# A change to a kernel

A Trainium2 kernel in Tile for eight cores. Each change is traced through the code before it is run; then its result is given, and at the end why.

## The inputs

From the reference program:

~~~python
kernel_name = 'mk_conv_attn_hybrid_d2_conv_nchw256_r2_53d833'
~~~

The reference program's inputs, by name, type and shape, before any split over the cores:

~~~text
x: bfloat16 [4, 128, 32, 32]
L0_conv_theta_w: bfloat16 [64, 128]
L0_conv_phi_w: bfloat16 [64, 128]
L0_conv_proj_w: bfloat16 [128, 128]
L1_attn_Wk: bfloat16 [128, 128]
L1_attn_bk: bfloat16 [128]
L1_attn_Wq: bfloat16 [128, 128]
L1_attn_bq: bfloat16 [128]
L1_attn_Wv: bfloat16 [128, 128]
L1_attn_bv: bfloat16 [128]
L1_ffn_Wg: bfloat16 [128, 8]
L1_ffn_bg: bfloat16 [8]
L1_ffn_W1: bfloat16 [8, 128, 512]
L1_ffn_b1: bfloat16 [8, 512]
L1_ffn_W2: bfloat16 [8, 512, 128]
L1_ffn_b2: bfloat16 [8, 128]
~~~

## The kernel

This version passes the check below.

~~~python
import contextlib
import numpy as np
from concourse import bass, mybir
from concourse.libnrt import get_dma_mask_from_physical, logical_to_physical_core_id
from concourse.replica_groups import get_hbm_peer
from concourse.masks import make_identity
F32 = mybir.dt.float32
BF = mybir.dt.bfloat16
U32 = mybir.dt.uint32
ACTF = mybir.ActivationFunctionType
OP = mybir.AluOpType
ET = mybir.EngineType
GROUPS = [list(range(8))]
RLO, RHI = 1e-25, 1e20
def input_shard_spec():
    return {"x": (("core_a", "core_b"), None, None, None)}
def kernel(tc, ins, outs):
    nc = tc.nc
    out = outs[0]
    x = ins["x"]
    E, H = 8, 512
    sc = float(1.0 / np.sqrt(128.0))
    with (
        tc.sbuf_pool(name="const", bufs=1) as cp,
        tc.sbuf_pool(name="work", bufs=4) as wp,
        tc.psum_pool(name="big", bufs=2) as pbig,
        tc.psum_pool(name="acc", bufs=2) as pacc,
        tc.psum_pool(name="misc", bufs=2) as pm,
    ):
        stack = contextlib.ExitStack()
        thw = cp.tile([64, 128], BF, name="thw")
        phw = cp.tile([64, 128], BF, name="phw")
        pjw = cp.tile([128, 128], BF, name="pjw")
        xf = cp.tile([128, 1024], BF, name="xf")
        xq = cp.tile([128, 514], BF, name="xq")
        xall = cp.tile([128, 8, 514], BF, name="xall")
        nhalf = cp.tile([128, 4], F32, name="nhalf")
        ones1 = cp.tile([128, 128], BF, name="ones1")
        bad = cp.tile([1, 1], mybir.dt.int32, name="bad")
        wqk = cp.tile([128, 2, 128], BF, name="wqk")
        wv = cp.tile([128, 128], BF, name="wv")
        bq = cp.tile([128, 1], BF, name="bq")
        bvb = cp.tile([128, 128], BF, name="bvb")
        w1 = cp.tile([128, E, H], BF, name="w1")
        w1b = cp.tile([128, E, H], BF, name="w1b")
        w1p = cp.tile([128, E, H], BF, name="w1p")
        w2 = cp.tile([128, E, 4, 128], BF, name="w2")
        wg = cp.tile([128, E], BF, name="wg")
        wgb = cp.tile([128, E], BF, name="wgb")
        wgp = cp.tile([128, E], BF, name="wgp")
        b2 = cp.tile([128, 128], BF, name="b2")
        ident = cp.tile([128, 128], BF, name="ident")
        warm = cp.tile([128, 512], BF, name="warm")
        eps = cp.tile([128, 1], F32, name="eps")
        iota8 = cp.tile([128, 8], F32, name="iota8")
        V0 = cp.tile([128, 8, 130], BF, name="V0")
        mine = cp.tile([128, 4, 258], BF, name="mine")
        theirs = cp.tile([128, 4, 258], BF, name="theirs")
        CH = [(0, 3), (3, 4)]
        everys = [cp.tile([128, 8, (b - a) * 128], BF, name=f"every{n}") for n, (a, b) in enumerate(CH)]
        nc.gpsimd.memset(b2[:], 0.0)
        nc.sync.dma_start(out=xf[:], in_=x.rearrange("b c h w -> (b c) (h w)"))
        nc.scalar.dma_start(out=phw[:], in_=ins["L0_conv_phi_w"][:, :])
        nc.sync.dma_start(out=thw[:], in_=ins["L0_conv_theta_w"][:, :])
        nc.scalar.dma_start(out=wqk[:, 0, :], in_=ins["L1_attn_Wq"][:, :])
        nc.scalar.preload_act_table_set("natural_log_exp_and_others")
        nc.sync.dma_start(out=pjw[:], in_=ins["L0_conv_proj_w"][:, :])
        nc.sync.dma_start(out=wqk[:, 1, :], in_=ins["L1_attn_Wk"][:, :])
        nc.sync.dma_start(out=bq[:], in_=ins["L1_attn_bq"].rearrange("(p o) -> p o", o=1))
        nc.sync.dma_start(out=wv[:], in_=ins["L1_attn_Wv"][:, :])
        nc.sync.dma_start(out=bvb[:], in_=ins["L1_attn_bv"].rearrange("(o d) -> o d", o=1).to_broadcast([128, 128]))
        w1d = ins["L1_ffn_W1"]
        nc.sync.dma_start(out=w1[:], in_=w1d.rearrange("e d h -> d e h"))
        nc.sync.dma_start(out=w1b[:], in_=w1d[:, 127:128, :].rearrange("e o h -> o e h").to_broadcast([128, E, H]))
        nc.sync.dma_start(out=w1p[127:128, :, :], in_=ins["L1_ffn_b1"].rearrange("(o e) h -> o e h", o=1))
        nc.sync.dma_start(out=wgp[127:128, :], in_=ins["L1_ffn_bg"].rearrange("(o e) -> o e", o=1))
        nc.sync.dma_start(out=wg[:], in_=ins["L1_ffn_Wg"][:, :])
        nc.sync.dma_start(out=wgb[:], in_=ins["L1_ffn_Wg"][127:128, :].to_broadcast([128, E]))
        nc.sync.dma_start(out=w2[:], in_=ins["L1_ffn_W2"].rearrange("e (p k) d -> p e k d", k=4))
        nc.sync.dma_start(out=b2[0:8, :], in_=ins["L1_ffn_b2"][:, :])
        xl2 = cp.tile([128, 4, 128], BF, name="xl2")
        nc.vector.memset(warm[:], 0.0)
        make_identity(nc, ident[:])
        nc.vector.memset(eps[:], 1e-5)
        nc.vector.memset(ones1[:], 1.0)
        nc.vector.memset(nhalf[:], -0.5)
        nc.vector.memset(V0[:, :, 128:130], 1.0)
        nc.vector.memset(mine[:, :, 256:258], 1.0)
        nc.gpsimd.iota(iota8[:], pattern=[[1, 8]], base=0, channel_multiplier=0, allow_small_or_imprecise_dtypes=True)
        nc.gpsimd.memset(xl2[:, :, 127:128], 1.0)
        def mm(o, l, r, start=True, stop=True):
            nc.tensor.matmul(o, l, r, start=start, stop=stop, skip_group_check=True)
        def acopy(o, i):
            nc.scalar.activation(out=o, in_=i, func=ACTF.Copy)
        vcopy = nc.vector.tensor_copy
        def mtile():
            return pm.tile([128, 512], F32, name="m")
        def big():
            return pbig.tile([128, 1024], F32, name="big")
        def pad(n):
            ps = big()
            for _ in range(n):
                mm(ps[:, 0:512], warm[:, 0:128], warm[:])
        def r3(ap, a):
            return ap.rearrange("p (a b) -> p a b", a=a)
        def fallback():
            kx = cp.tile([128, 8, 128], BF, name="f_k")
            kv1 = cp.tile([128, 8, 130], BF, name="f_v")
            fv0 = cp.tile([128, 8, 130], BF, name="f_v0")
            fb_ = cp.tile([128, 8, 128], F32, name="f_t1b")
            xb = cp.tile([128, 1024], BF, name="f_xb")
            pr = cp.tile([128, 1024], BF, name="f_p")
            pt = cp.tile([128, 8, 128], BF, name="f_pt")
            gq = cp.tile([128, 128], BF, name="f_g")
            xs = cp.tile([128, 128], BF, name="f_xs")
            xsT = cp.tile([128, 128], BF, name="f_xsT")
            ft = cp.tile([128, 128], F32, name="f_t")
            fx = cp.tile([128, 128], BF, name="f_x")
            fxT = cp.tile([128, 128], BF, name="f_xT")
            mx = cp.tile([128, 1], F32, name="f_mx")
            fl = cp.tile([128, 1], F32, name="f_l")
            fst = cp.tile([128, 6], F32, name="f_st")
            fmv = cp.tile([128, 2], F32, name="f_mv")
            frs = cp.tile([128, 1], F32, name="f_rs")
            fm8 = cp.tile([128, 8], F32, name="f_m8")
            fix = cp.tile([128, 8], U32, name="f_ix")
            fif = cp.tile([128, 8], F32, name="f_if")
            fp = cp.tile([128, 2], F32, name="f_pp")
            fw = cp.tile([128, 2, 8], F32, name="f_w")
            fwb = cp.tile([128, 8], BF, name="f_wb")
            fwT = cp.tile([8, 128], BF, name="f_wT")
            fh = cp.tile([128, 4, 128], BF, name="f_h")
            fo = cp.tile([128, 1024], BF, name="f_o")
            nc.vector.memset(fv0[:, :, 128:130], 1.0)
            nc.vector.memset(kv1[:, :, 128:130], 1.0)
            def attend(q, keys, vals, scale):
                ps = big()
                for h in range(2):
                    mm(ps[:, h * 512 : h * 512 + 512], q, keys[h])
                nc.vector.tensor_reduce(out=mx[:], in_=ps[:], axis=mybir.AxisListType.X, op=OP.max)
                nc.vector.tensor_scalar(out=mx[:], in0=mx[:], scalar1=-scale, scalar2=None, op0=OP.mult)
                nc.scalar.activation(out=pr[:], in_=ps[:], func=ACTF.Exp, scale=scale, bias=mx[:])
                for h in range(2):
                    pq = mtile()
                    for t in range(4):
                        o = (h * 4 + t) * 128
                        mm(pq[:, t * 128 : t * 128 + 128], pr[:, o : o + 128], ident[:])
                    vcopy(pt[:, h * 4 : h * 4 + 4, :], r3(pq[:], 4))
                po = pacc.tile([128, 512], F32, name="acc")
                for t in range(8):
                    mm(po[:, 0:129], pt[:, t, :], vals[:, t, 0:129], start=(t == 0), stop=(t == 7))
                nc.vector.reciprocal(out=fl[:], in_=po[:, 128:129])
                return po
            def norm(w):
                nc.vector.bn_stats(out=fst[:], in_=ft[:])
                nc.vector.bn_aggr(out=fmv[:], in_=fst[:])
                nc.scalar.activation(out=frs[:], in_=fmv[:, 1:2], func=ACTF.Ln, bias=eps[:])
                nc.scalar.activation(out=frs[:], in_=frs[:], func=ACTF.Exp, scale=-0.5)
                nc.vector.tensor_scalar(
                    out=fx[:, 0:w], in0=ft[:, 0:w], scalar1=fmv[:, 0:1], scalar2=frs[:], op0=OP.subtract, op1=OP.mult
                )
                if w == 127:
                    nc.vector.memset(fx[:, 127:128], 1.0)
                ps = mtile()
                mm(ps[:, 0:128], fx[:], ident[:])
                return ps
            with tc.For_i(0, 4, 1) as b:
                for hh in range(2):
                    vcopy(xb[:, hh * 512 : hh * 512 + 512], xall[:, bass.ds(b * 2 + hh, 1), 0:512])
                for h in range(2):
                    ps = mtile()
                    for t in range(4):
                        o = (h * 4 + t) * 128
                        mm(ps[:, t * 128 : t * 128 + 128], xb[:, o : o + 128], pjT[:])
                    vcopy(fv0[:, h * 4 : h * 4 + 4, 0:128], r3(ps[:], 4))
                with tc.For_i(0, 8, 1) as i:
                    vcopy(xs[:], xb[:, bass.ds(i * 128, 128)])
                    ps = mtile()
                    mm(ps[:, 0:128], Mt[:], xs[:])
                    vcopy(gq[:], ps[:, 0:128])
                    po = attend(gq[:], [xb[:, 0:512], xb[:, 512:1024]], fv0, 0.125)
                    ps = mtile()
                    mm(ps[:, 0:128], xs[:], ident[:])
                    vcopy(ft[:], ps[:, 0:128])
                    nc.vector.scalar_tensor_tensor(
                        out=ft[:], in0=po[:, 0:128], scalar=fl[:], in1=ft[:], op0=OP.mult, op1=OP.add
                    )
                    nc.vector.tensor_tensor(out=fb_[:, bass.ds(i, 1), :], in0=ft[:], in1=bvb[:], op=OP.add)
                    ps = norm(128)
                    vcopy(fxT[:], ps[:, 0:128])
                    vcopy(kx[:, bass.ds(i, 1), :], fxT[:])
                    ps = mtile()
                    mm(ps[:, 0:128], fxT[:], wv[:])
                    vcopy(kv1[:, bass.ds(i, 1), 0:128], ps[:, 0:128])
                with tc.For_i(0, 8, 1) as i:
                    vcopy(xs[:], kx[:, bass.ds(i, 1), :])
                    ps = mtile()
                    mm(ps[:, 0:128], AT[:], xs[:])
                    nc.vector.tensor_scalar(out=gq[:], in0=ps[:, 0:128], scalar1=gb[:], scalar2=None, op0=OP.add)
                    po = attend(gq[:], [kx[:, 0:4, :], kx[:, 4:8, :]], kv1, sc)
                    vcopy(ft[:], fb_[:, bass.ds(i, 1), :])
                    nc.vector.scalar_tensor_tensor(
                        out=ft[:], in0=po[:, 0:128], scalar=fl[:], in1=ft[:], op0=OP.mult, op1=OP.add
                    )
                    ps = norm(127)
                    vcopy(fxT[:], ps[:, 0:128])
                    lg = mtile()
                    mm(lg[:, 0:8], fxT[:], wgp[:])
                    nc.vector.max(out=fm8[:], in_=lg[:, 0:8])
                    nc.vector.max_index(out=fix[:], in_max=fm8[:], in_values=lg[:, 0:8])
                    vcopy(fif[:], fix[:])
                    nc.vector.tensor_tensor(out=fp[:, 0:1], in0=fm8[:, 0:1], in1=fm8[:, 1:2], op=OP.subtract)
                    nc.scalar.activation(out=fp[:, 0:1], in_=fp[:, 0:1], func=ACTF.Tanh, scale=0.5)
                    nc.vector.tensor_scalar(
                        out=fp[:, 1:2], in0=fp[:, 0:1], scalar1=-0.5, scalar2=0.5, op0=OP.mult, op1=OP.add
                    )
                    nc.vector.tensor_scalar(
                        out=fp[:, 0:1], in0=fp[:, 0:1], scalar1=0.5, scalar2=0.5, op0=OP.mult, op1=OP.add
                    )
                    for n in range(2):
                        nc.vector.tensor_scalar(
                            out=fw[:, n, :], in0=iota8[:], scalar1=fif[:, n : n + 1], scalar2=fp[:, n : n + 1],
                            op0=OP.is_equal, op1=OP.mult,
                        )
                    nc.vector.tensor_tensor(out=fw[:, 0, :], in0=fw[:, 0, :], in1=fw[:, 1, :], op=OP.add)
                    vcopy(fwb[:], fw[:, 0, :])
                    ps = mtile()
                    mm(ps[0:8, 0:128], fwb[:], ident[:])
                    vcopy(fwT[:], ps[0:8, 0:128])
                    for e in range(E):
                        ps = mtile()
                        for k in range(4):
                            mm(ps[:, k * 128 : k * 128 + 128], w1p[:, e, k:512:4], fxT[:])
                        nc.scalar.activation(out=fh[:], in_=r3(ps[:], 4), func=ACTF.Gelu)
                        py = pacc.tile([128, 512], F32, name="acc")
                        for k in range(4):
                            mm(py[:, 0:128], fh[:, k, :], w2[:, e, k, :], start=(k == 0), stop=(k == 3))
                        nc.vector.scalar_tensor_tensor(
                            out=ft[:], in0=py[:, 0:128], scalar=fw[:, 0, e : e + 1], in1=ft[:], op0=OP.mult, op1=OP.add
                        )
                    vcopy(fx[:], ft[:])
                    ps = mtile()
                    mm(ps[:, 0:128], b2[0:8, :], fwT[:], start=True, stop=False)
                    mm(ps[:, 0:128], fx[:], ident[:], start=False, stop=True)
                    vcopy(fo[:, bass.ds(i * 128, 128)], ps[:, 0:128])
                ob_ = out.rearrange("b c h w -> c b (h w)")
                for d0, s0, n in ((0, 0, 512), (640, 512, 384), (512, 896, 128)):
                    nc.sync.dma_start(out=ob_[:, bass.ds(b, 1), d0 : d0 + n], in_=fo[:, s0 : s0 + n])
        Mt = cp.tile([128, 128], BF, name="Mt")
        G0 = cp.tile([128, 512], BF, name="G0")
        pjT = cp.tile([128, 128], BF, name="pjT")
        xT = cp.tile([128, 4, 128], F32, name="xT")
        P0 = [cp.tile([128, 8, 128], BF, name=f"P0_{i}") for i in range(4)]
        rl = cp.tile([128, 8], F32, name="rl")
        mv1 = cp.tile([128, 4, 2], F32, name="mv1")
        mv2 = cp.tile([128, 4, 2], F32, name="mv2")
        rs1 = cp.tile([128, 4], F32, name="rs1")
        rs2 = cp.tile([128, 4], F32, name="rs2")
        lv2 = cp.tile([128, 4], F32, name="lv2")
        t1 = cp.tile([128, 4, 128], F32, name="t1")
        t1b = cp.tile([128, 4, 128], F32, name="t1b")
        t2 = cp.tile([128, 4, 128], F32, name="t2")
        xl1 = cp.tile([128, 4, 128], BF, name="xl1")
        G1 = cp.tile([128, 512], BF, name="G1")
        wT_ = cp.tile([128, 2, 128], BF, name="wqkT")
        AT = cp.tile([128, 128], BF, name="AT")
        gb = cp.tile([128, 1], F32, name="gb")
        P1 = cp.tile([128, 8, 512], BF, name="P1")
        xT2 = cp.tile([128, 4, 128], BF, name="xT2")
        st1 = cp.tile([128, 4, 6], F32, name="st1")
        st2 = cp.tile([128, 4, 6], F32, name="st2")
        wgt = cp.tile([128, 4, 8], F32, name="wgt")
        wb = cp.tile([128, 4, 128], BF, name="wb")
        nc.vector.memset(wb[:], 0.0)
        stack.enter_context(tc.manual_schedule(engines={ET.PE, ET.Activation, ET.DVE}))
        def rstd(mv, rs, a, b):
            lv = wp.tile([128, 4], F32, name="lv")
            nc.scalar.activation(out=lv[:, a:b], in_=mv[:, a:b, 1], func=ACTF.Ln, bias=eps[:])
            nc.scalar.activation(out=rs[:, a:b], in_=lv[:, a:b], func=ACTF.Exp, scale=-0.5)
        def normalize(t, mv, rs, dst, i, width):
            nc.vector.tensor_scalar(
                out=dst[:, i, 0:width], in0=t[:, i, 0:width], scalar1=mv[:, i, 0:1], scalar2=rs[:, i : i + 1],
                op0=OP.subtract, op1=OP.mult,
            )
        def recip(po, stage, i):
            c = stage * 4 + i
            nc.vector.reciprocal(out=rl[:, c : c + 1], in_=po[:, 128:129])
        def resid(po, stage, i, t_out, res):
            c = stage * 4 + i
            nc.vector.scalar_tensor_tensor(
                out=t_out[:, i, :], in0=po[:, 0:128], scalar=rl[:, c : c + 1], in1=res[:, i, :], op0=OP.mult, op1=OP.add
            )
        def stats(t, st, i):
            nc.vector.bn_stats(out=st[:, i, :], in_=t[:, i, :])
        def aggr(st, mv, i):
            nc.vector.bn_aggr(out=mv[:, i, :], in_=st[:, i, :])
        with tc.collective(replica_groups=GROUPS, shared_outs=[theirs[:]], sems=2) as cc:
            pid = nc.vector.partition_id()
            half = pid % 2
            for _ in range(6):
                ps = big()
                mm(ps[:, 0:512], warm[:, 0:128], warm[:])
            pMt = mtile()
            mm(pMt[:, 0:128], thw[:], phw[:])
            ps = big()
            mm(ps[:, 0:512], warm[:, 0:128], warm[:])
            vcopy(xq[:, 0:384], xf[:, bass.ds(half * 640, 384)])
            vcopy(Mt[:], pMt[:, 0:128])
            vcopy(xq[:, 384:512], xf[:, bass.ds(384 + half * 128, 128)])
            pG = mtile()
            mm(pG[:, 0:128], Mt[:], xq[:, 0:128])
            mm(pG[:, 128:512], Mt[:], xq[:, 128:512])
            vcopy(G0[:, 0:128], pG[:, 0:128])
            pPj = mtile()
            mm(pPj[:, 0:128], pjw[:], ident[:])
            vcopy(G0[:, 128:512], pG[:, 128:512])
            acopy(pjT[:], pPj[:, 0:128])
            def st0(i):
                ps = big()
                for t in range(8):
                    mm(ps[:, t * 128 : t * 128 + 128], xf[:, t * 128 : t * 128 + 128], G0[:, i * 128 : i * 128 + 128])
                nc.scalar.activation(out=P0[i][:], in_=r3(ps[:], 8), func=ACTF.Exp, scale=0.125)
            pos = {}
            def pv0(i):
                po = pacc.tile([128, 512], F32, name="acc")
                for t in range(8):
                    mm(po[:, 0:129], P0[i][:, t, :], V0[:, t, 0:129], start=(t == 0), stop=(t == 7))
                pos[i] = po
            def resid0(i):
                resid(pos[i], 0, i, t1, xT)
            def v0(j):
                ps = mtile()
                for i in range(4):
                    t = j * 4 + i
                    mm(ps[:, i * 128 : i * 128 + 128], xf[:, t * 128 : t * 128 + 128], pjT[:])
                vcopy(V0[:, j * 4 : j * 4 + 4, 0:128], r3(ps[:], 4))
            st0(0)
            v0(0)
            st0(1)
            v0(1)
            pX = mtile()
            for i in range(4):
                mm(pX[:, i * 128 : i * 128 + 128], xq[:, i * 128 : i * 128 + 128], ident[:])
            vcopy(xT[:], r3(pX[:], 4))
            st0(2)
            pv0(0)
            recip(pos[0], 0, 0)
            resid0(0)
            st0(3)
            pv0(1)
            stats(t1, st1, 0)
            aggr(st1, mv1, 0)
            recip(pos[1], 0, 1)
            ps = mtile()
            mm(ps[:, 0:128], wqk[:, 0, :], ident[:])
            mm(ps[:, 128:256], wqk[:, 1, :], ident[:])
            resid0(1)
            pv0(2)
            rstd(mv1, rs1, 0, 1)
            acopy(wT_[:], r3(ps[:, 0:256], 2))
            stats(t1, st1, 1)
            recip(pos[2], 0, 2)
            aggr(st1, mv1, 1)
            resid0(2)
            pv0(3)
            rstd(mv1, rs1, 1, 2)
            normalize(t1, mv1, rs1, xl1, 0, 128)
            stats(t1, st1, 2)
            recip(pos[3], 0, 3)
            ps = mtile()
            mm(ps[:, 0:128], wT_[:, 0, :], wT_[:, 1, :])
            mm(ps[:, 128:129], wT_[:, 1, :], bq[:])
            aggr(st1, mv1, 2)
            resid0(3)
            acopy(AT[:], ps[:, 0:128])
            acopy(gb[:], ps[:, 128:129])
            normalize(t1, mv1, rs1, xl1, 1, 128)
            stats(t1, st1, 3)
            aggr(st1, mv1, 3)
            def kv_a(i, cp_):
                ps = mtile()
                for u in range(2):
                    mm(ps[:, u * 128 : u * 128 + 128], xl1[:, i + u, :], ident[:])
                cp_(mine[:, i : i + 2, 0:128], r3(ps[:, 0:256], 2))
            def kv_b(i):
                ps = mtile()
                for u in range(2):
                    mm(ps[:, u * 128 : u * 128 + 128], mine[:, i + u, 0:128], wv[:])
                acopy(mine[:, i : i + 2, 128:256], r3(ps[:, 0:256], 2))
            def kv_g(i, g_dve):
                pg = pacc.tile([128, 512], F32, name="acc")
                mm(pg[:, 256:512], AT[:], mine[:, i : i + 2, 0:128])
                g = G1[:, i * 128 : i * 128 + 256]
                if g_dve:
                    nc.vector.tensor_scalar(out=g, in0=pg[:, 256:512], scalar1=gb[:], scalar2=None, op0=OP.add)
                else:
                    nc.scalar.activation(out=g, in_=pg[:, 256:512], func=ACTF.Identity, bias=gb[:])
            def exchange(a, b, sem, waits):
                for arm in tc.SwitchCoreId([ET.Pool], n=128):
                    peer = get_hbm_peer(arm.pa)
                    cc.remote_dma(
                        theirs[:, a:b, :], mine[:, a:b, :], remote_sem=cc.sems[sem],
                        pid=peer.peer_pid, routing_id=peer.peer_routing_id, dma_engine_mask=0xFFFF,
                    )
                    for wa, wb, ws in waits:
                        cc.wait_inc(cc.sems[ws], 16, acquire=[theirs[:, wa:wb, :]])
            kv_a(0, acopy)
            rstd(mv1, rs1, 2, 4)
            pad(1)
            kv_g(0, False)
            kv_b(0)
            exchange(0, 2, 0, [])
            pad(2)
            normalize(t1, mv1, rs1, xl1, 2, 128)
            normalize(t1, mv1, rs1, xl1, 3, 128)
            def kT(t):
                return (mine if t < 4 else theirs)[:, t % 4, 0:128]
            def vv(t):
                return (mine if t < 4 else theirs)[:, t % 4, 128:257]
            def s1(t0, q0, q1, nt=2):
                ps = big()
                n = (q1 - q0) * 128
                w = 1024 // nt
                for u in range(nt):
                    mm(ps[:, u * w : u * w + n], kT(t0 + u), G1[:, q0 * 128 : q1 * 128])
                nc.scalar.activation(
                    out=P1[:, t0 : t0 + nt, q0 * 128 : q1 * 128], in_=r3(ps[:], nt)[:, :, 0:n], func=ACTF.Exp, scale=sc
                )
            accs = []
            def pv1(q, ts):
                o = accs[0] if q == 0 else accs[1][:, (q - 1) * 160 : (q - 1) * 160 + 160]
                for t in ts:
                    mm(
                        o[:, 0:129], P1[:, t, q * 128 : q * 128 + 128], vv(t),
                        start=(t == 0 and q < 2), stop=(t == 7),
                    )
            def w1prime(e):
                nc.vector.tensor_tensor(out=w1p[0:127, e, :], in0=w1[0:127, e, :], in1=w1b[0:127, e, :], op=OP.subtract)
            kv_a(2, vcopy)
            s1(0, 0, 2)
            kv_g(2, True)
            kv_b(2)
            exchange(2, 4, 1, [(0, 2, 0), (2, 4, 1)])
            for i in range(4):
                nc.gpsimd.tensor_tensor(out=t1b[:, i, :], in0=t1[:, i, :], in1=bvb[:], op=OP.add)
            s1(0, 2, 4)
            s1(2, 0, 4)
            nc.vector.tensor_tensor(out=wgp[0:127, :], in0=wg[0:127, :], in1=wgb[0:127, :], op=OP.subtract)
            for e in range(6):
                w1prime(e)
            for q in range(2):
                accs.append(pacc.tile([128, 512], F32, name="acc"))
            s1(4, 0, 1, 4)
            pv1(0, range(0, 4))
            s1(4, 1, 4)
            pv1(0, range(4, 8))
            s1(6, 1, 4)
            for q in (1, 2, 3):
                pv1(q, range(0, 6))
            for q in (1, 2, 3):
                pv1(q, range(6, 8))
            pad(4)
        nc.scalar.preload_act_table_set("gelu_and_others")
        def rstd2(a, b):
            nc.gpsimd.tensor_tensor(out=rs2[:, a:b], in0=lv2[:, a:b], in1=nhalf[:, a:b], op=OP.pow)
        def veps(a, b):
            nc.vector.tensor_scalar(out=lv2[:, a:b], in0=mv2[:, a:b, 1], scalar1=1e-5, scalar2=None, op0=OP.add)
        ac3 = accs[1][:, 0:480].rearrange("p (a b) -> p a b", a=3)
        def resid2(q):
            resid(accs[0] if q == 0 else ac3[:, q - 1, :], 1, q, t2, t1b)
        recip(accs[0], 1, 0)
        resid2(0)
        stats(t2, st2, 0)
        aggr(st2, mv2, 0)
        veps(0, 1)
        rstd2(0, 1)
        w1prime(6)
        w1prime(7)
        for ev in everys:
            nc.gpsimd.memset(ev[:], 0.0)
        nc.gpsimd.memset(xall[:, :, 512:514], 1.0)
        nc.vector.memset(xq[:, 512:514], 1.0)
        cc = stack.enter_context(
            tc.collective(replica_groups=GROUPS, shared_outs=[xall[:]] + [ev[:] for ev in everys], sems=3, stream="gather")
        )
        def send_to_rank0(dst, src, sem, first):
            for arm in tc.SwitchCoreId([ET.Pool], n=128):
                r = arm.logical % 8
                tgts = {q: logical_to_physical_core_id(arm.logical - r + q) for q in range(8)}
                masks = {q: get_dma_mask_from_physical(tgts[q], tgts[0]) for q in range(1, 8)}
                if r == 0:
                    if first:
                        cc.wait_entry_barrier(synchronizes=[dst[:]])
                    nc.gpsimd.tensor_copy(dst[:, 0, :], src[:])
                    cc.wait_inc(sem, sum(m.bit_count() for m in masks.values()), acquire=[dst[:]])
                else:
                    cc.remote_dma(
                        dst[:, r, :], src[:], remote_sem=sem, pid=tgts[0] % 8, routing_id=arm.pa.rid,
                        dma_engine_mask=masks[r],
                    )
        clampd = cp.tile([128, 8], F32, name="clampd")
        def guard(step):
            if step == 0:
                nc.vector.tensor_scalar(out=clampd[:], in0=rl[:], scalar1=RLO, scalar2=RHI, op0=OP.max, op1=OP.min)
            elif step == 1:
                nc.vector.tensor_tensor(out=clampd[:], in0=clampd[:], in1=rl[:], op=OP.is_equal)
            else:
                nc.vector.tensor_reduce(out=xq[:, 512:513], in_=clampd[:], axis=mybir.AxisListType.X, op=OP.min)
                send_to_rank0(xall, xq, cc.sems[0], True)
        fm = cp.tile([128, 4], BF, name="fm")
        def flag_pool():
            f = xall[:, :, 512]
            nc.gpsimd.tensor_tensor(out=fm[:], in0=f[:, 0:4], in1=f[:, 4:8], op=OP.mult)
            nc.gpsimd.tensor_tensor(out=fm[:, 0:2], in0=fm[:, 0:2], in1=fm[:, 2:4], op=OP.mult)
            nc.gpsimd.tensor_tensor(out=fm[:, 0:1], in0=fm[:, 0:1], in1=fm[:, 1:2], op=OP.mult)
        def flag():
            pf = mtile()
            mm(pf[:, 0:1], ones1[:], fm[:, 0:1])
            nc.vector.tensor_scalar(out=bad[:], in0=pf[0:1, 0:1], scalar1=127.5, scalar2=None, op0=OP.is_lt)
        def tpose(q, n=1):
            ps = mtile()
            for i in range(n):
                mm(ps[:, i * 128 : i * 128 + 128], xl2[:, q + i, :], ident[:])
            vcopy(xT2[:, q : q + n, :], r3(ps[:, 0 : n * 128], n))
        hbs = {}
        def w1mm(u):
            q, e2 = divmod(u, 4)
            ps = big()
            for j in range(2):
                for k in range(4):
                    o = (j * 4 + k) * 128
                    mm(ps[:, o : o + 128], w1p[:, 2 * e2 + j, k:512:4], xT2[:, q, :])
            hb = wp.tile([128, 8, 128], BF, name="hb")
            step = 4 if u == 15 else 8
            for k in range(0, 8, step):
                nc.scalar.activation(
                    out=hb[:, k : k + step, :], in_=r3(ps[:, k * 128 : (k + step) * 128], step), func=ACTF.Gelu
                )
            hbs[u] = hb
        ob = cp.tile([128, 4, 128], BF, name="ob")
        obo = cp.tile([128, 4, 128], BF, name="obo")
        t2o = cp.tile([128, 4, 128], F32, name="t2o")
        oT = cp.tile([128, 512], BF, name="oT")
        def w2mm(u):
            q, e2 = divmod(u, 4)
            hb = hbs[u]
            pys = [pacc.tile([128, 512], F32, name="acc"), mtile() if u > 12 else pacc.tile([128, 512], F32, name="acc")]
            for j in range(2):
                for k in range(4):
                    mm(pys[j][:, 0:128], hb[:, j * 4 + k, :], w2[:, 2 * e2 + j, k, :], start=(k == 0), stop=(k == 3))
            for j, (t, o) in enumerate(((t2, ob), (t2o, obo))):
                e = 2 * e2 + j
                if e == 1:
                    nc.vector.tensor_scalar(
                        out=t2o[:, q, :], in0=pys[1][:, 0:128], scalar1=wgt[:, q, 1:2], scalar2=None, op0=OP.mult
                    )
                else:
                    nc.vector.scalar_tensor_tensor(
                        out=(o if e2 == 3 else t)[:, q, :], in0=pys[j][:, 0:128], scalar=wgt[:, q, e : e + 1],
                        in1=t[:, q, :], op0=OP.mult, op1=OP.add,
                    )
        wTt = cp.tile([128, 4, 128], BF, name="wT")
        GR = ((0, 1), (1, 4))
        gs = {}
        def gate_a(c):
            a, b = GR[c]
            n = b - a
            lg = mtile()
            for i in range(n):
                mm(lg[:, i * 8 : i * 8 + 8], xT2[:, a + i, :], wgp[:])
            m8 = cp.tile([128, n, 8], F32, name=f"m8{c}")
            ix = cp.tile([128, n, 8], U32, name=f"ix{c}")
            th = cp.tile([128, n], F32, name=f"th{c}")
            oh = cp.tile([128, 2, n, 8], F32, name=f"oh{c}")
            df = cp.tile([128, n, 8], F32, name=f"df{c}")
            sm = cp.tile([128, n, 8], F32, name=f"sm{c}")
            for i in range(n):
                nc.vector.max(out=m8[:, i, :], in_=lg[:, i * 8 : i * 8 + 8])
            nc.vector.tensor_tensor(out=th[:], in0=m8[:, :, 0], in1=m8[:, :, 1], op=OP.subtract)
            nc.scalar.activation(out=th[:], in_=th[:], func=ACTF.Tanh, scale=0.5)
            for i in range(n):
                nc.vector.max_index(out=ix[:, i, :], in_max=m8[:, i, :], in_values=lg[:, i * 8 : i * 8 + 8])
            gs[c] = (ix, th, oh, df, sm)
        def gate_b(c):
            ix, th, oh, df, sm = gs[c]
            n = GR[c][1] - GR[c][0]
            io = iota8[:].rearrange("p (o a) -> p o a", o=1).to_broadcast([128, n, 8])
            for k in range(2):
                nc.vector.tensor_tensor(
                    out=oh[:, k], in0=io, in1=ix[:, :, k : k + 1].to_broadcast([128, n, 8]), op=OP.is_equal
                )
            nc.vector.tensor_scalar(out=oh[:], in0=oh[:], scalar1=0.5, scalar2=None, op0=OP.mult)
            nc.vector.tensor_tensor(out=df[:], in0=oh[:, 0], in1=oh[:, 1], op=OP.subtract)
            nc.vector.tensor_tensor(out=sm[:], in0=oh[:, 0], in1=oh[:, 1], op=OP.add)
        def gate_c(c):
            ix, th, oh, df, sm = gs[c]
            a, b = GR[c]
            for i in range(b - a):
                nc.vector.scalar_tensor_tensor(
                    out=wgt[:, a + i, :], in0=df[:, i, :], scalar=th[:, i : i + 1], in1=sm[:, i, :],
                    op0=OP.mult, op1=OP.add,
                )
            nc.gpsimd.tensor_copy(wb[:, a:b, 0:8], wgt[:, a:b, :])
        def wtrans():
            ps = mtile()
            for i in range(4):
                mm(ps[:, i * 128 : i * 128 + 128], wb[:, i, :], ident[:])
            acopy(wTt[:], r3(ps[:], 4))
        outv = out.rearrange("b c h w -> c b (h w)")
        def finish(n):
            a, b = CH[n]
            w = (b - a) * 128
            ps = big() if n else mtile()
            for i in range(a, b):
                o = ps[:, (i - a) * 128 : (i - a) * 128 + 128]
                mm(o, b2[:], wTt[:, i, :], start=True, stop=False)
                mm(o, ob[:, i, :], ident[:], start=False, stop=False)
                mm(o, obo[:, i, :], ident[:], start=False, stop=True)
            src = oT[:, a * 128 : b * 128]
            vcopy(src, ps[:, 0:w])
            send_to_rank0(everys[n], src, cc.sems[1 + n], False)
            if n == 0:
                ev = everys[0][:].rearrange("p (b hh) f -> p b hh f", hh=2)
                for hh, o in ((0, 0), (1, 640)):
                    nc.sync.dma_start(out=outv[:, :, o : o + 384], in_=ev[:, :, hh, :])
            else:
                nc.sync.dma_start(
                    out=outv[:, :, 384:640], in_=everys[1][:].rearrange("p (b hh) f -> p b (hh f)", hh=2)
                )
        def norm2(q):
            normalize(t2, mv2, rs2, xl2, q, 127)
        norm2(0)
        nc.vector.reciprocal(out=rl[:, 5:8], in_=ac3[:, :, 128])
        tpose(0)
        resid2(1)
        w1mm(0)
        resid2(2)
        gate_a(0)
        w1mm(1)
        resid2(3)
        gate_b(0)
        for q in (1, 2, 3):
            stats(t2, st2, q)
        gate_c(0)
        for q in (1, 2, 3):
            aggr(st2, mv2, q)
        veps(1, 4)
        rstd2(1, 4)
        NU = 16
        for u in range(NU):
            if u + 2 < NU:
                w1mm(u + 2)
            if u == 12:
                finish(0)
            w2mm(u)
            if u == 0:
                for q in (1, 2, 3):
                    norm2(q)
            elif u == 1:
                tpose(1, 3)
            elif u == 2:
                gate_a(1)
            elif u == 3:
                gate_b(1)
                gate_c(1)
            elif u in (5, 6, 7):
                guard(u - 5)
            elif u == 9:
                wtrans()
            elif u == 10:
                flag_pool()
            elif u == 13:
                flag()
        finish(1)
        stack.close()
        isbad = nc.values_load(bad[0:1, 0:1], min_val=0, max_val=1)
        with tc.If(isbad != 0, preferred_fallthrough_block=False):
            fallback()
~~~

## The check

Each version is built for the chip and then run in the instruction-level simulator with its race detector on. The run must end, and the outputs must be finite and agree with the reference within bounds. A version can fail by a data race, a semaphore race, a deadlock, NaN or inf, wrong values, a read of memory that it has not written, or a refusal by the build. The simulator fills memory that was never written with NaN and refuses most reads of bytes that still belong to an earlier tile. Tile gives a tile its slot at its first write; tiles of one tag take their slots in the order in which the code first writes them, while other ready work may be reordered; a deadlock over slots is found when the kernel is built.

## Change 1, to the kernel above

~~~diff
--- before.py
+++ after.py
@@ -277,8 +277,8 @@
             lv = wp.tile([128, 4], F32, name="lv")
             nc.scalar.activation(out=lv[:, a:b], in_=mv[:, a:b, 1], func=ACTF.Ln, bias=eps[:])
             nc.scalar.activation(out=rs[:, a:b], in_=lv[:, a:b], func=ACTF.Exp, scale=-0.5)
-        def normalize(t, mv, rs, dst, i, width):
-            nc.vector.tensor_scalar(
+        def normalize(t, mv, rs, dst, i, width, eng=nc.vector):
+            eng.tensor_scalar(
                 out=dst[:, i, 0:width], in0=t[:, i, 0:width], scalar1=mv[:, i, 0:1], scalar2=rs[:, i : i + 1],
                 op0=OP.subtract, op1=OP.mult,
             )
@@ -364,17 +364,17 @@
             resid0(2)
             pv0(3)
             rstd(mv1, rs1, 1, 2)
-            normalize(t1, mv1, rs1, xl1, 0, 128)
+            normalize(t1, mv1, rs1, xl1, 0, 128, nc.gpsimd)
+            normalize(t1, mv1, rs1, xl1, 1, 128, nc.gpsimd)
+            recip(pos[3], 0, 3)
             stats(t1, st1, 2)
-            recip(pos[3], 0, 3)
             ps = mtile()
             mm(ps[:, 0:128], wT_[:, 0, :], wT_[:, 1, :])
             mm(ps[:, 128:129], wT_[:, 1, :], bq[:])
+            resid0(3)
             aggr(st1, mv1, 2)
-            resid0(3)
             acopy(AT[:], ps[:, 0:128])
             acopy(gb[:], ps[:, 128:129])
-            normalize(t1, mv1, rs1, xl1, 1, 128)
             stats(t1, st1, 3)
             aggr(st1, mv1, 3)
             def kv_a(i, cp_):
@@ -404,8 +404,8 @@
                     )
                     for wa, wb, ws in waits:
                         cc.wait_inc(cc.sems[ws], 16, acquire=[theirs[:, wa:wb, :]])
-            kv_a(0, acopy)
             rstd(mv1, rs1, 2, 4)
+            kv_a(0, vcopy)
             pad(1)
             kv_g(0, False)
             kv_b(0)
@@ -440,11 +440,11 @@
             s1(0, 0, 2)
             kv_g(2, True)
             kv_b(2)
+            s1(2, 0, 2)
             exchange(2, 4, 1, [(0, 2, 0), (2, 4, 1)])
             for i in range(4):
                 nc.gpsimd.tensor_tensor(out=t1b[:, i, :], in0=t1[:, i, :], in1=bvb[:], op=OP.add)
-            s1(0, 2, 4)
-            s1(2, 0, 4)
+            s1(0, 2, 4, 4)
             nc.vector.tensor_tensor(out=wgp[0:127, :], in0=wg[0:127, :], in1=wgb[0:127, :], op=OP.subtract)
             for e in range(6):
                 w1prime(e)
@@ -562,45 +562,47 @@
         wTt = cp.tile([128, 4, 128], BF, name="wT")
         GR = ((0, 1), (1, 4))
         gs = {}
-        def gate_a(c):
+        def gate(c):
             a, b = GR[c]
             n = b - a
             lg = mtile()
-            for i in range(n):
-                mm(lg[:, i * 8 : i * 8 + 8], xT2[:, a + i, :], wgp[:])
             m8 = cp.tile([128, n, 8], F32, name=f"m8{c}")
             ix = cp.tile([128, n, 8], U32, name=f"ix{c}")
             th = cp.tile([128, n], F32, name=f"th{c}")
             oh = cp.tile([128, 2, n, 8], F32, name=f"oh{c}")
             df = cp.tile([128, n, 8], F32, name=f"df{c}")
             sm = cp.tile([128, n, 8], F32, name=f"sm{c}")
-            for i in range(n):
+            io = iota8[:].rearrange("p (o a) -> p o a", o=1).to_broadcast([128, n, 8])
+            def logits():
+                for i in range(n):
+                    mm(lg[:, i * 8 : i * 8 + 8], xT2[:, a + i, :], wgp[:])
+            def mx(i):
                 nc.vector.max(out=m8[:, i, :], in_=lg[:, i * 8 : i * 8 + 8])
-            nc.vector.tensor_tensor(out=th[:], in0=m8[:, :, 0], in1=m8[:, :, 1], op=OP.subtract)
-            nc.scalar.activation(out=th[:], in_=th[:], func=ACTF.Tanh, scale=0.5)
-            for i in range(n):
+            def mi(i):
                 nc.vector.max_index(out=ix[:, i, :], in_max=m8[:, i, :], in_values=lg[:, i * 8 : i * 8 + 8])
-            gs[c] = (ix, th, oh, df, sm)
-        def gate_b(c):
-            ix, th, oh, df, sm = gs[c]
-            n = GR[c][1] - GR[c][0]
-            io = iota8[:].rearrange("p (o a) -> p o a", o=1).to_broadcast([128, n, 8])
-            for k in range(2):
+            def diff():
+                nc.vector.tensor_tensor(out=th[:], in0=m8[:, :, 0], in1=m8[:, :, 1], op=OP.subtract)
+                nc.scalar.activation(out=th[:], in_=th[:], func=ACTF.Tanh, scale=0.5)
+            def onehot(k):
                 nc.vector.tensor_tensor(
                     out=oh[:, k], in0=io, in1=ix[:, :, k : k + 1].to_broadcast([128, n, 8]), op=OP.is_equal
                 )
-            nc.vector.tensor_scalar(out=oh[:], in0=oh[:], scalar1=0.5, scalar2=None, op0=OP.mult)
-            nc.vector.tensor_tensor(out=df[:], in0=oh[:, 0], in1=oh[:, 1], op=OP.subtract)
-            nc.vector.tensor_tensor(out=sm[:], in0=oh[:, 0], in1=oh[:, 1], op=OP.add)
-        def gate_c(c):
-            ix, th, oh, df, sm = gs[c]
-            a, b = GR[c]
-            for i in range(b - a):
-                nc.vector.scalar_tensor_tensor(
-                    out=wgt[:, a + i, :], in0=df[:, i, :], scalar=th[:, i : i + 1], in1=sm[:, i, :],
-                    op0=OP.mult, op1=OP.add,
-                )
-            nc.gpsimd.tensor_copy(wb[:, a:b, 0:8], wgt[:, a:b, :])
+            def halve():
+                nc.vector.tensor_scalar(out=oh[:], in0=oh[:], scalar1=0.5, scalar2=None, op0=OP.mult)
+            def parts():
+                nc.vector.tensor_tensor(out=df[:], in0=oh[:, 0], in1=oh[:, 1], op=OP.subtract)
+                nc.vector.tensor_tensor(out=sm[:], in0=oh[:, 0], in1=oh[:, 1], op=OP.add)
+            def weights():
+                for i in range(n):
+                    nc.vector.scalar_tensor_tensor(
+                        out=wgt[:, a + i, :], in0=df[:, i, :], scalar=th[:, i : i + 1], in1=sm[:, i, :],
+                        op0=OP.mult, op1=OP.add,
+                    )
+                nc.gpsimd.tensor_copy(wb[:, a:b, 0:8], wgt[:, a:b, :])
+            return (
+                [logits] + [lambda i=i: mx(i) for i in range(n)] + [diff] + [lambda i=i: mi(i) for i in range(n)]
+                + [lambda k=k: onehot(k) for k in range(2)] + [halve, parts, weights]
+            )
         def wtrans():
             ps = mtile()
             for i in range(4):
@@ -629,23 +631,27 @@
                 )
         def norm2(q):
             normalize(t2, mv2, rs2, xl2, q, 127)
+        def weave(*lists):
+            for i in range(max(len(l) for l in lists)):
+                for l in lists:
+                    if i < len(l):
+                        l[i]()
         norm2(0)
         nc.vector.reciprocal(out=rl[:, 5:8], in_=ac3[:, :, 128])
+        resid2(1)
         tpose(0)
-        resid2(1)
+        g0 = gate(0)
+        g0[0]()
         w1mm(0)
+        w1mm(1)
         resid2(2)
-        gate_a(0)
-        w1mm(1)
         resid2(3)
-        gate_b(0)
-        for q in (1, 2, 3):
-            stats(t2, st2, q)
-        gate_c(0)
-        for q in (1, 2, 3):
-            aggr(st2, mv2, q)
-        veps(1, 4)
-        rstd2(1, 4)
+        weave(
+            g0[1:],
+            [lambda q=q: stats(t2, st2, q) for q in (1, 2, 3)]
+            + [lambda q=q: aggr(st2, mv2, q) for q in (1, 2, 3)]
+            + [lambda: veps(1, 4), lambda: rstd2(1, 4)],
+        )
         NU = 16
         for u in range(NU):
             if u + 2 < NU:
@@ -659,10 +665,15 @@
             elif u == 1:
                 tpose(1, 3)
             elif u == 2:
-                gate_a(1)
+                g1 = gate(1)
+                for f in g1[:5]:
+                    f()
             elif u == 3:
-                gate_b(1)
-                gate_c(1)
+                for f in g1[5:8]:
+                    f()
+            elif u == 4:
+                for f in g1[8:]:
+                    f()
             elif u in (5, 6, 7):
                 guard(u - 5)
             elif u == 9:
~~~

### Trace

1. The hunks in order.
 - `normalize` gains `eng=nc.vector`; no buffer changes.
 - Layer-1 prologue: normalizes of `xl1` rows 0 and 1 go to `nc.gpsimd`; `recip(pos[3], 0, 3)` and `resid0(3)` move earlier on VectorE. Buffers `t1, mv1, rs1, xl1, rl`.
 - `rstd(mv1, rs1, 2, 4)` moves ahead of `kv_a(0, vcopy)`, whose copy moves from ScalarE to VectorE; one "m" tile, `mine[:, 0:2, 0:128]`.
 - Scores: `s1(2, 0, 2)` is added before the second exchange, and `s1(0, 2, 4, 4)` replaces two calls; "big" tiles, `P1`.
 - `gate_a/b/c` become one list of closures; "m" tile `lg`, the same `cp` tiles, `wgt`, `wb`.
 - `weave` interleaves the gate-0 steps with `stats/aggr/veps/rstd2`; the order of `tpose(0)`, `resid2`, `w1mm` changes.
 - In the unit loop, gate 1 is spread over u = 2, 3 and 4, instead of 2 and 3.

2. Is `tensor_scalar` legal on the Pool engine here? Inputs `t1` (fp32), `mv1[:, i, 0:1]`, `rs1[:, i:i+1]` (both fp32) and output `xl1` (bf16) are all SBUF `cp` tiles, so the Trainium skill's PSUM page rule that GpSimd cannot touch PSUM is not hit. Writers: `aggr(st1, mv1, 0)` and `aggr(st1, mv1, 1)` both precede; `rstd(mv1, rs1, 0, 1)` and `rstd(mv1, rs1, 1, 2)` also precede. The only reader, `kv_a(0)`, runs on TensorE, a different engine, and Tile generates that wait from the tile accesses. Pool is outside the manual schedule, but the first exchange needs `mine`, which needs `xl1`, so it cannot overtake the normalizes in a harmful way.

3. Does moving `recip(pos[3])` and `resid0(3)` block VectorE? It waits for `pv0(3)` on TensorE. The acc slot for `pv0(3)` is that of `pos[1]`, freed by `resid0(1)`, already earlier on VectorE. `stats(t1, st1, 3)` still follows `resid0(3)`, and `aggr(st1, mv1, 2)` still follows `stats(t1, st1, 2)`. No cycle.

4. `rstd(mv1, rs1, 2, 4)` on ScalarE needs `aggr(st1, mv1, 3)`, which VectorE issues before the `kv_a(0)` copy. The copy needs the two matmuls on `xl1`, which need Pool. The "m" slot taken by `kv_a(0)` was that of the `wT_` transposes, released by `acopy(wT_[:], ...)`. ScalarE then runs `kv_g(0, False)`, which waits for `mine` rows 0 and 1 through TensorE. Each wait points backward in program order.

5. Do the scores still cover `P1`? The old calls gave t = 0,1 for q 0..1 and 2..3, and t = 2,3 for q 0..3. Now `s1(0,0,2)` gives t 0,1 × q 0,1; `s1(2,0,2)` gives t 2,3 × q 0,1; `s1(0,2,4,4)` gives t 0..3 × q 2,3. The union is complete. In the last call n = 256 and w = 1024/4 = 256, so the four outputs start at columns 0, 256, 512 and 768, two per 512-column bank. Each has `start=True`, and the second clears the bits of the first; the PSUM page of the Trainium skill says `first_mm` clears bits, not data, and nothing accumulates afterwards. `G1` for q 0,1 comes from `kv_g(0)`, for q 2,3 from `kv_g(2, True)`, and `mine` rows 2,3 from `kv_a(2, vcopy)`, all earlier.

6. Gate 0: GR[0] = (0, 1), n = 1. The list is logits, mx0, diff, mi0, onehot0, onehot1, halve, parts, weights: nine entries. `g0[0]()` writes `lg` after `tpose(0)` filled `xT2[:, 0, :]`. `lg` holds an "m" slot until `max_index`; the next "m" tile is `tpose(1, 3)` at u = 1, after the weave. Loop variables are bound with `i=i` and `k=k`, so late binding is not a problem.

7. Weave: `g0[1:]` has 8 entries, the other list 3 + 3 + 2 = 8. The order is mx0, stats1, diff, stats2, mi0, stats3, onehot0, aggr1, onehot1, aggr2, halve, aggr3, parts, veps, weights, rstd2. `resid2(1..3)` all precede `stats`; `aggr` follows each `stats`; `veps` precedes `rstd2`. `weights` writes `wgt[:, 0, :]` before the loop, so `w2mm(0..3)`, q = 0, are served. Tanh now sits after `w1mm(1)`'s Gelu on ScalarE; `w1mm(2)` can still have the "big" slot freed by Gelu 0, so no wait closes a circle.

8. Gate 1: GR[1] = (1, 4), n = 3. Indices: 0 logits, 1..3 mx, 4 diff, 5..7 mi, 8..9 onehot, 10 halve, 11 parts, 12 weights. `g1[:5]` runs at u = 2, `g1[5:8]` at u = 3, `g1[8:]` at u = 4. Each step is present once and in a correct order among themselves. Does `weights` come before its readers?

9. Readers: `q, e2 = divmod(u, 4)` in `w2mm`. Trips u = 0, 1, 2, 3 have q = 0. Trip u = 4 gives q = 1, e2 = 0. The loop body issues `w1mm(u + 2)`, then `w2mm(u)`, and only afterwards the chain holding `elif u == 4:`. So at u = 4 the sequence is `w1mm(6)`, `w2mm(4)`, then onehot, halve, parts, weights. `w2mm(4)` reads `scalar=wgt[:, q, e : e + 1]` with q = 1, e = 0, and `scalar1=wgt[:, q, 1:2]` for e = 1. The old code had `gate_c(1)` at u = 3, after `w2mm(3)` and before `w2mm(4)`.

10. Has anything else written `wgt[:, 1, :]`? The tile comes from `cp.tile([128, 4, 8], F32, name="wgt")`; the `memset` next to it is of `wb`, not of `wgt`. The sole writer is `weights`; gate 0 wrote only row 0. Can the scheduler move the write ahead? VectorE is listed in `manual_schedule(engines={ET.PE, ET.Activation, ET.DVE})`, both instructions are on VectorE, and the traced dependency is write after read, so the read stays first. The 8 floats per partition of row 1 were never written, hence NaN fill. The consumer would spread it into `t2[:, 1, :]` and `t2o[:, 1, :]`, then `ob` and the output.

11. Remaining places: u = 5 (q = 1) and later follow the write. `wtrans` at u = 9 reads `wb` after the Pool copy in `weights`. `guard` at u = 5..7 is unaffected, since the `elif` values stay disjoint.

12. Weighing: the score split, Pool normalize and weave close. The late gate 1 does not: at u = 4 the expert weights of query tile 1 are consumed one step before they exist, on every schedule. No deadlock precedes it, since the read waits on nothing. The forecast is a failure by reading never-written bytes of `wgt`; NaN in the output is its consequence if the read itself is not what is reported.

Verdict before the run: it reads memory that it has not written, or goes out of bounds (chance of passing: 3 in 100).

### Result

The version read memory that it had not written, or went out of bounds.

~~~text
concourse.bass_interp.WorkerFailure: Worker process crashed during simulation: 1 (exit code 1), 2 (exit code 1), 3 (exit code 1), 4 (exit code 1), 5 (exit code 1), 6 (exit code 1), 7 (exit code 1), 8 (exit code 1)
Worker 1 raised RuntimeError: Attempt to read data for sbuf tensor wgt_197 (id: 63) accessed memory that's uninitialized
(The other workers' errors are in this exception's `raised`, and on stderr.)
~~~

## Trying a fix

Steps 9 and 10 found it: the message's `wgt_197` is `wgt`, whose row 1 `w2mm(4)` reads before the `elif u == 4:` branch runs `weights`. Running `g1[8:]` ahead of `w2mm(4)` supplies the row and keeps gate 1 over three trips.

~~~diff
--- before.py
+++ after.py
@@ -657,4 +657,7 @@
             if u + 2 < NU:
                 w1mm(u + 2)
+            if u == 4:
+                for f in g1[8:]:
+                    f()
             if u == 12:
                 finish(0)
@@ -672,7 +675,4 @@
                 for f in g1[5:8]:
                     f()
-            elif u == 4:
-                for f in g1[8:]:
-                    f()
             elif u in (5, 6, 7):
                 guard(u - 5)
~~~

At u = 4 the five closures from index 8 on now precede `w2mm(4)`, so rows 1 to 3 of `wgt` are written before their first read. Their inputs `ix` and `th` come from trips 2 and 3. No tile or slot is added, and `lg` is last read at u = 3. What remains is a second fault in the score, Pool or weave hunks that the first one hid; their traced orders and coverage hold, so that risk is small. Chance of passing: 92 in 100.

The patched version passed the check.

The pass confirms that `weights` now comes before `w2mm(4)`; the patched version was not run on a chip. It cures the fault: the five closures keep trip u = 4 and only move within it. Given up is their place after the combines of `w2mm(4)`, which they now precede on VectorE. The Pool, score and weave hunks passed together; no run tested one alone. The code shows no further place to mend.

## Why change 1 failed

The deciding rule is the check's own, that memory must be written before it is read. Before the change `gate_c(1)` ran at the end of trip u = 3, ahead of the first q = 1 reader, `w2mm(4)`. The result on a chip could not be trusted either (not run): the Trainium skill gives VectorE a strict FIFO, so query tile 1 would take whatever bytes lie in its row as weights for experts 0 and 1.

The trace in hindsight. Step 9 decided it, with step 10 excluding any other writer of row 1. Step 12 overstates in "the read waits on nothing": the instruction also takes `pys[j][:, 0:128]`, so it waits for the TensorE matmuls into that tile. What it does not wait for is a write of row 1. The counts of steps 5, 7 and 8 hold on recount: four 256-column outputs in `s1(0, 2, 4, 4)`, 8 by 8 in the weave, and 13 entries in `gate(1)` with `weights` at index 12. The patched version keeps the Pool normalizes, the score split and the weave, so its pass agrees with steps 2 to 7 in the simulator.

To carry over. When a block of closures is spread over the trips of an unrolled loop, find the trip whose body first reads the result and check that the closure which writes what is read runs before that read, counting where in the trip the closures stand.
